# A change to a kernel

A Trainium2 kernel in Tile for eight cores. Each change is traced through the code before it is run; then its result is given, and at the end why.

## The reference

~~~python
import numpy as np
import jax
import jax.numpy as jnp
def _softmax(x, axis=-1):
    return jax.nn.softmax(x, axis=axis)
def _gelu(x):
    return jax.nn.gelu(x, approximate=True)
def _silu(x):
    return jax.nn.silu(x)
def _sigmoid(x):
    return jax.nn.sigmoid(x)
def _layernorm(x, axis=-1, eps=1e-05):
    m = jnp.mean(x, axis=axis, keepdims=True)
    v = jnp.var(x, axis=axis, keepdims=True)
    return (x - m) / jnp.sqrt(v + eps)
def _scatter_add(tgt, idx, src, axis=0):
    return tgt.at[idx].add(src)
def _segment_sum(src, seg, n):
    return jax.ops.segment_sum(src, seg, n)
kernel_name = 'mk_seq_postln_d1_jaxref_r4_e8e2b7'
def setup_float32(seed: int=0):
    np.random.seed(seed)
    _w = jnp.asarray
    def _L0_attn_setup():
        import jax, jax.numpy as jnp
        import numpy as np
        EMB = 256
        HEADS = 16
        HEADSIZE = EMB // HEADS
        EPS = 1e-05
        def _layernorm(x, g, b):
            m = jnp.mean(x, axis=-1, keepdims=True)
            v = jnp.mean((x - m) ** 2, axis=-1, keepdims=True)
            return (x - m) * jax.lax.rsqrt(v + EPS) * g + b
        key = jax.random.key(0)
        ks = jax.random.split(key, 6)
        B, T = (4, 512)
        s = 1.0 / np.sqrt(EMB)
        return {'x': jax.random.normal(ks[0], (B, T, EMB), dtype=jnp.float32), 'Wk': jax.random.normal(ks[1], (EMB, EMB), dtype=jnp.float32) * s, 'Wq': jax.random.normal(ks[2], (EMB, EMB), dtype=jnp.float32) * s, 'Wv': jax.random.normal(ks[3], (EMB, EMB), dtype=jnp.float32) * s, 'Wo': jax.random.normal(ks[4], (EMB, EMB), dtype=jnp.float32) * s, 'bo': jnp.zeros((EMB,), dtype=jnp.float32), 'kln_g': jnp.ones((HEADSIZE,), dtype=jnp.float32), 'kln_b': jnp.zeros((HEADSIZE,), dtype=jnp.float32), 'qln_g': jnp.ones((HEADSIZE,), dtype=jnp.float32), 'qln_b': jnp.zeros((HEADSIZE,), dtype=jnp.float32)}
    _L0_attn_in = _L0_attn_setup()
    def _L0_ffn_setup():
        import jax, jax.numpy as jnp
        import numpy as np
        B, T, D, E, FF, K = (4, 256, 256, 8, 512, 2)
        SINKHORN_ITERS = 3
        def _sinkhorn(log_alpha, iters=SINKHORN_ITERS):
            for _ in range(iters):
                log_alpha = log_alpha - jax.nn.logsumexp(log_alpha, axis=-1, keepdims=True)
                log_alpha = log_alpha - jax.nn.logsumexp(log_alpha, axis=-2, keepdims=True)
            gates = jnp.exp(log_alpha)
            return gates / (jnp.sum(gates, axis=-1, keepdims=True) + 1e-08)
        key = jax.random.key(0)
        ks = jax.random.split(key, 7)
        scale = 0.02
        return {'x': jax.random.normal(ks[0], (B, T, D), dtype=jnp.float32), 'router_w': jax.random.normal(ks[1], (E, D), dtype=jnp.float32) * scale, 'router_b': jnp.zeros((E,), dtype=jnp.float32), 'temperature': jnp.ones((1,), dtype=jnp.float32) * 0.5, 'wg': jax.random.normal(ks[2], (E, D, FF), dtype=jnp.float32) * scale, 'wp': jax.random.normal(ks[3], (E, D, FF), dtype=jnp.float32) * scale, 'wo': jax.random.normal(ks[4], (E, FF, D), dtype=jnp.float32) * scale}
    _L0_ffn_in = _L0_ffn_setup()
    _d = {'L0_attn_x': _L0_attn_in['x'], 'L0_attn_Wk': _L0_attn_in['Wk'], 'L0_attn_Wq': _L0_attn_in['Wq'], 'L0_attn_Wv': _L0_attn_in['Wv'], 'L0_attn_Wo': _L0_attn_in['Wo'], 'L0_attn_bo': _L0_attn_in['bo'], 'L0_attn_kln_g': _L0_attn_in['kln_g'], 'L0_attn_kln_b': _L0_attn_in['kln_b'], 'L0_attn_qln_g': _L0_attn_in['qln_g'], 'L0_attn_qln_b': _L0_attn_in['qln_b'], 'L0_ffn_router_w': _L0_ffn_in['router_w'], 'L0_ffn_router_b': _L0_ffn_in['router_b'], 'L0_ffn_temperature': _L0_ffn_in['temperature'], 'L0_ffn_wg': _L0_ffn_in['wg'], 'L0_ffn_wp': _L0_ffn_in['wp'], 'L0_ffn_wo': _L0_ffn_in['wo']}
    _x0 = _d['L0_attn_x']
    _d['L0_attn_x'] = jax.random.normal(jax.random.fold_in(jax.random.key(0), 1), (8, 512, 256), dtype=_x0.dtype)
    del _x0
    return _d
def reference_float32(L0_attn_x, L0_attn_Wk, L0_attn_Wq, L0_attn_Wv, L0_attn_Wo, L0_attn_bo, L0_attn_kln_g, L0_attn_kln_b, L0_attn_qln_g, L0_attn_qln_b, L0_ffn_router_w, L0_ffn_router_b, L0_ffn_temperature, L0_ffn_wg, L0_ffn_wp, L0_ffn_wo):
    def _L0_attn_ref(x, Wk, Wq, Wv, Wo, bo, kln_g, kln_b, qln_g, qln_b):
        import jax, jax.numpy as jnp
        import numpy as np
        EMB = 256
        HEADS = 16
        HEADSIZE = EMB // HEADS
        EPS = 1e-05
        def _layernorm(x, g, b):
            m = jnp.mean(x, axis=-1, keepdims=True)
            v = jnp.mean((x - m) ** 2, axis=-1, keepdims=True)
            return (x - m) * jax.lax.rsqrt(v + EPS) * g + b
        B, T, E = x.shape
        k = jnp.einsum('bte,fe->btf', x, Wk).reshape(B, T, HEADS, HEADSIZE)
        q = jnp.einsum('bte,fe->btf', x, Wq).reshape(B, T, HEADS, HEADSIZE)
        v = jnp.einsum('bte,fe->btf', x, Wv).reshape(B, T, HEADS, HEADSIZE)
        k = _layernorm(k, kln_g, kln_b)
        q = _layernorm(q, qln_g, qln_b)
        scale = E ** (-0.25)
        q = q * scale
        k = k * scale
        dot = jnp.einsum('bihd,bjhd->bhij', q, k)
        causal = jnp.triu(jnp.ones((T, T), dtype=bool), k=1)
        dot = jnp.where(causal, -jnp.inf, dot)
        att = jax.nn.softmax(dot, axis=-1)
        out = jnp.einsum('bhij,bjhd->bihd', att, v).reshape(B, T, E)
        return jnp.einsum('bte,fe->btf', out, Wo) + bo
    def _L0_ffn_ref(x, router_w, router_b, temperature, wg, wp, wo):
        import jax, jax.numpy as jnp
        import numpy as np
        B, T, D, E, FF, K = (4, 256, 256, 8, 512, 2)
        SINKHORN_ITERS = 3
        def _sinkhorn(log_alpha, iters=SINKHORN_ITERS):
            for _ in range(iters):
                log_alpha = log_alpha - jax.nn.logsumexp(log_alpha, axis=-1, keepdims=True)
                log_alpha = log_alpha - jax.nn.logsumexp(log_alpha, axis=-2, keepdims=True)
            gates = jnp.exp(log_alpha)
            return gates / (jnp.sum(gates, axis=-1, keepdims=True) + 1e-08)
        temp = jnp.maximum(temperature, 0.1)
        scores = (jnp.einsum('btd,ed->bte', x, router_w) + router_b) / temp
        gates = _sinkhorn(scores)
        topk_vals, topk_idx = jax.lax.top_k(gates, K)
        topk_gates = topk_vals / (jnp.sum(topk_vals, axis=-1, keepdims=True) + 1e-08)
        g = jax.nn.relu(jnp.einsum('btd,edf->btef', x, wg))
        p = jnp.einsum('btd,edf->btef', x, wp)
        all_out = jnp.einsum('btef,efd->bted', g * p, wo)
        gathered = jnp.take_along_axis(all_out, topk_idx[..., None], axis=2)
        expert_out = jnp.sum(gathered * topk_gates[..., None], axis=2)
        return x + expert_out
    x = L0_attn_x
    x = _layernorm(x + _L0_attn_ref(x, L0_attn_Wk, L0_attn_Wq, L0_attn_Wv, L0_attn_Wo, L0_attn_bo, L0_attn_kln_g, L0_attn_kln_b, L0_attn_qln_g, L0_attn_qln_b), axis=-1)
    x = _layernorm(x + _L0_ffn_ref(x, L0_ffn_router_w, L0_ffn_router_b, L0_ffn_temperature, L0_ffn_wg, L0_ffn_wp, L0_ffn_wo), axis=-1)
    return x
_drawn_inputs = setup_float32
def setup_float32(seed=0):
    import zlib
    import numpy as np
    out = dict(_drawn_inputs(seed))
    spreads = {'L0_attn_bo': (0.0, 0.1),
     'L0_attn_kln_g': (1.0, 0.6),
     'L0_attn_kln_b': (0.0, 0.8),
     'L0_attn_qln_g': (1.0, 0.6),
     'L0_attn_qln_b': (0.0, 0.8),
     'L0_ffn_router_b': (0.0, 0.8)}
    factors = {'L0_ffn_router_w': 5.449, 'L0_ffn_wg': 5.779, 'L0_ffn_wp': 4.774, 'L0_ffn_wo': 4.775}
    for name, (base, spread) in spreads.items():
        noise = np.random.default_rng([zlib.crc32(name.encode()), seed]).standard_normal(out[name].shape)
        drawn = base * np.exp(spread * noise) if base else spread * noise
        out[name] = jnp.asarray(drawn.astype(out[name].dtype))
    for name, factor in factors.items():
        out[name] = (out[name] * factor).astype(out[name].dtype)
    return out
def setup_inputs():
    return {k: jnp.asarray(v).astype(jnp.bfloat16) for k, v in setup_float32(0).items()}
def reference(**inputs):
    out = reference_float32(**{k: v.astype(jnp.float32) for k, v in inputs.items()})
    return jax.tree.map(lambda v: v.astype(jnp.bfloat16), out)
~~~

## The kernel

This version passes the check below.

~~~python
import concourse.bass as bass
import concourse.tile as tile
from concourse import mybir
from concourse.libnrt import PhysicalAddress, get_dma_mask_from_physical, logical_to_physical_core_id
F32 = mybir.dt.float32
BF = mybir.dt.bfloat16
I32 = mybir.dt.int32
ALU = mybir.AluOpType
ACTF = mybir.ActivationFunctionType
AX = mybir.AxisListType
EPS = 1e-5
EARLY, LATE = 4, 12
DENSE = 4
CAP = 112
S_LIMIT2 = 76.0 ** 2
def input_shard_spec():
    return {"L0_attn_x": (("core_a", "core_b", "hbm"), None, None)}
def kernel(tc, ins, outs):
    nc = tc.nc
    out = outs[0]
    x_d = ins["L0_attn_x"]
    with (
        tc.sbuf_pool(name="const", bufs=1) as cp,
        tc.sbuf_pool(name="wts", bufs=1) as wp_,
        tc.sbuf_pool(name="act", bufs=1) as ap_,
        tc.sbuf_pool(name="work", bufs=3) as wk,
        tc.psum_pool(name="ps_s", bufs=3) as ps_s,
        tc.psum_pool(name="ps_m", bufs=2) as ps_m,
        tc.psum_pool(name="ps_o", bufs=3) as ps_o,
    ):
        with tc.manual_schedule(engines={mybir.EngineType.PE, mybir.EngineType.DVE, mybir.EngineType.Activation, mybir.EngineType.Pool}):
            nc.scalar.preload_act_table_set("natural_log_exp_and_others")
            x_tok = ap_.tile([128, 4, 256], BF, name="x_tok")
            Wsb = {n: wp_.tile([128, 2, 256], BF, name=f"sb_{n}") for n in ("Wk", "Wq", "Wv", "Wo")}
            def load_w(eng, n):
                eng.dma_start(out=Wsb[n][:], in_=ins["L0_attn_" + n].rearrange("(b p) e -> p b e", p=128))
            p4 = cp.tile([16, 4], BF, name="p4")
            def load_p(eng, i):
                n = ("qln_g", "qln_b", "kln_g", "kln_b")[i]
                eng.dma_start(out=p4[:, i:i + 1], in_=ins["L0_attn_" + n].rearrange("(d o) -> d o", o=1))
            for hf in range(2):
                nc.sync.dma_start(out=x_tok[:, 2 * hf:2 * hf + 2], in_=x_d[0, 256 * hf:256 * hf + 256].rearrange("(b p) e -> p b e", p=128))
            load_w(nc.scalar, "Wk")
            load_w(nc.scalar, "Wq")
            load_p(nc.sync, 0)
            load_p(nc.sync, 1)
            load_p(nc.scalar, 2)
            load_p(nc.scalar, 3)
            load_w(nc.sync, "Wv")
            load_w(nc.sync, "Wo")
            rwb = cp.tile([8, 256], BF, name="rwb")
            nc.sync.dma_start(out=rwb[:], in_=ins["L0_ffn_router_w"][:, :])
            bo_b = cp.tile([128, 256], BF, name="bo_b")
            nc.sync.dma_start(out=bo_b[:], in_=ins["L0_attn_bo"][:].partition_broadcast(128))
            rb_b = cp.tile([128, 8], BF, name="rb_b")
            nc.sync.dma_start(out=rb_b[:], in_=ins["L0_ffn_router_b"][:].partition_broadcast(128))
            tmp_b = cp.tile([128, 1], BF, name="tmp_b")
            nc.sync.dma_start(out=tmp_b[:], in_=ins["L0_ffn_temperature"][:].partition_broadcast(128))
            wg = [wp_.tile([128, 2, 2, 512], BF, name=f"wg{h}") for h in range(4)]
            wpj = [wp_.tile([128, 2, 2, 512], BF, name=f"wpj{h}") for h in range(4)]
            wo = [wp_.tile([128, 2, 4, 256], BF, name=f"wo{h}") for h in range(4)]
            for h in range(4):
                e = slice(2 * h, 2 * h + 2)
                nc.sync.dma_start(out=wg[h][:], in_=ins["L0_ffn_wg"][e].rearrange("e (k p) f -> p e k f", p=128))
                nc.sync.dma_start(out=wpj[h][:], in_=ins["L0_ffn_wp"][e].rearrange("e (k p) f -> p e k f", p=128))
                nc.sync.dma_start(out=wo[h][:], in_=ins["L0_ffn_wo"][e].rearrange("e (k p) f -> p e k f", p=128))
            warm = cp.tile([128, 512], BF, name="warm")
            nc.vector.memset(warm[:], 0.0)
            ident = cp.tile([128, 128], BF, name="ident")
            nc.vector.memset(ident[:], 0.0)
            blk = cp.tile([128, 8, 16], BF, name="blk")
            nc.vector.memset(blk[:], 1.0 / 16)
            nc.gpsimd.affine_select(out=ident[:], in_=ident[:], compare_op=ALU.not_equal, fill=1.0, base=0, pattern=[[-1, 128]], channel_multiplier=1)
            nc.gpsimd.affine_select(out=blk[:], in_=blk[:], compare_op=ALU.is_ge, fill=0.0, base=0, pattern=[[-16, 8], [0, 16]], channel_multiplier=1)
            nc.gpsimd.affine_select(out=blk[:], in_=blk[:], compare_op=ALU.is_ge, fill=0.0, base=15, pattern=[[16, 8], [0, 16]], channel_multiplier=-1)
            blk2 = blk[:].rearrange("p a b -> p (a b)")
            epsc = cp.tile([128, 1], F32, name="epsc")
            nc.vector.memset(epsc[:], EPS)
            mhalf = cp.tile([128, 1], F32, name="mhalf")
            nc.vector.memset(mhalf[:], -0.5)
            va = ap_.tile([128, 4, 16, 17], BF, name="va")
            nc.vector.memset(va[:, :, :, 16:17], 1.0)
            onesf = cp.tile([128, 128], F32, name="onesf")
            nc.vector.memset(onesf[:], 1.0)
            cen = cp.tile([128, 128], BF, name="cen")
            nc.vector.tensor_tensor(out=cen[:], in0=ident[:], in1=blk2, op=ALU.subtract)
            r16 = cp.tile([16, 8, 16], BF, name="r16")
            nc.vector.tensor_copy(r16[:], ident[0:16, 0:16].unsqueeze(1).to_broadcast([16, 8, 16]))
            identf = cp.tile([128, 128], F32, name="identf")
            nc.gpsimd.tensor_copy(identf[:], ident[:])
            aTs = ap_.tile([128, 2, 512], BF, name="aTs")
            nc.gpsimd.memset(aTs[:], 0.0)
            def bank(pool, tag, name, dt=F32):
                return pool.tile([128, 512 if dt == F32 else 1024], dt, name=name, tag=tag)
            xT = ap_.tile([128, 2, 512], BF, name="xT")
            WT = {n: wp_.tile([128, 2, 256], BF, name=f"T_{n}") for n in Wsb}
            def warm_mm(n):
                pwarm = ps_o.tile([128, 512], F32, name="pwarm", tag="o")
                for _ in range(n):
                    nc.tensor.matmul(pwarm[:], lhsT=warm[:, 0:128], rhs=warm[:], start=True, stop=True, skip_group_check=True)
            warm_mm(5)
            def xT_part(k):
                pt = ps_o.tile([128, 512], BF, name="pt", tag="o") if k else ps_o.tile([128, 512], BF, name="pt", tag="o")
                for b in range(4):
                    nc.tensor.transpose(pt[:, b * 128:(b + 1) * 128], x_tok[:, b, k * 128:(k + 1) * 128], ident[:])
                (nc.scalar.copy if k else nc.vector.tensor_copy)(xT[:, k, :], pt[:])
            def wT_cen(n, pw):
                for k in range(2):
                    for fb in range(2):
                        nc.tensor.matmul(pw[:, k * 256 + fb * 128:k * 256 + fb * 128 + 128], lhsT=Wsb[n][:, fb, k * 128:(k + 1) * 128], rhs=cen[:], start=True, stop=True, skip_group_check=True)
                nc.vector.tensor_copy(WT[n][:, 0, :], pw[:, 0:256])
                nc.scalar.copy(WT[n][:, 1, :], pw[:, 256:512])
            def wT_plain(n, cp_eng):
                pw = bank(ps_o, "o", "pwb")[:, 0:256].bitcast(BF)
                for k in range(2):
                    for fb in range(2):
                        nc.tensor.transpose(pw[:, k * 256 + fb * 128:k * 256 + fb * 128 + 128], Wsb[n][:, fb, k * 128:(k + 1) * 128], ident[:])
                cp_eng(WT[n][:].rearrange("p k f -> p (k f)"), pw)
            kT = [ap_.tile([128, 512], BF, name=f"kT{c}") for c in range(2)]
            qm = [ap_.tile([128, 4, 8, 128], BF, name=f"qm{c}") for c in range(2)]
            nt = {}
            def qk_mm(n, c, pq):
                for k in range(2):
                    nc.tensor.matmul(pq, lhsT=WT[n][:, k, c * 128:(c + 1) * 128], rhs=xT[:, k, :], start=(k == 0), stop=(k == 1))
                sq = wk.tile([128, 512], BF, name="sq")
                nc.scalar.activation(sq[:], pq, ACTF.Square)
                nt[n, c] = [pq, sq]
            def qk_var(n, c, pv):
                nc.tensor.matmul(pv, lhsT=blk2, rhs=nt[n, c][1][:], start=True, stop=True)
                rs = wk.tile([128, 512], F32, name="rs", bufs=2)
                nc.scalar.activation(rs[:], pv, ACTF.Ln, bias=epsc[:])
                nc.scalar.activation(rs[:], rs[:], ACTF.Exp, scale=-0.5)
                nt[n, c].append(rs)
            def qk_mul(n, c):
                pq, _, rs = nt[n, c]
                qn = wk.tile([128, 512], BF, name="qn")
                nc.vector.tensor_tensor(out=qn[:], in0=pq, in1=rs[:], op=ALU.mult)
                nt[n, c].append(qn)
            def k_fin(c):
                nc.vector.tensor_scalar(out=kT[c][:], in0=nt["Wk", c][3][:], scalar1=gb[:, 2:3], scalar2=gb[:, 3:4], op0=ALU.mult, op1=ALU.add)
            def q_fin(c, heads, eng):
                qv = nt["Wq", c][3][:].rearrange("p (b i) -> p b i", b=4)
                for a in heads:
                    eng.tensor_scalar(out=qm[c][:, :, a, :], in0=qv, scalar1=sc[:, a:a + 1], scalar2=bs[:, a:a + 1], op0=ALU.mult, op1=ALU.add)
            def v_part(h, pv):
                for i in range(2):
                    b = 2 * h + i
                    for k in range(2):
                        nc.tensor.matmul(pv[:, i * 256:i * 256 + 256], lhsT=xT[:, k, b * 128:(b + 1) * 128], rhs=WT["Wv"][:, k, :], start=(k == 0), stop=(k == 1), skip_group_check=True)
                nc.scalar.copy(va[:, 2 * h:2 * h + 2, :, 0:16], pv.rearrange("p (b h d) -> p b h d", b=2, d=16))
            prow = cp.tile([1, 4, 16], BF, name="prow")
            for i, nm in enumerate(("qln_g", "kln_g", "qln_b", "kln_b")):
                nc.gpsimd.dma_start(out=prow[:, i, :], in_=ins["L0_attn_" + nm].rearrange("(o d) -> o d", o=1))
            gb = cp.tile([128, 4], F32, name="gb")
            sc = cp.tile([128, 8], F32, name="sc")
            bs = cp.tile([128, 8], F32, name="bs")
            wT_cen("Wk", bank(ps_s, "s", "pwk"))
            xT_part(0)
            xT_part(1)
            wT_cen("Wq", bank(ps_s, "s", "pwq"))
            qk_mm("Wq", 0, bank(ps_s, "s", "pq0")[:])
            qk_mm("Wk", 0, bank(ps_s, "s", "pk0")[:])
            pgb4 = bank(ps_o, "o", "pgb4")[:, 0:4]
            nc.tensor.matmul(pgb4, lhsT=r16[:].rearrange("p a d -> p (a d)"), rhs=p4[:], start=True, stop=True)
            nc.vector.tensor_copy(gb[:], pgb4)
            nc.vector.tensor_scalar(out=sc[:], in0=blk[:, :, 0], scalar1=gb[:, 0:1], scalar2=None, op0=ALU.mult)
            nc.vector.tensor_scalar(out=bs[:], in0=blk[:, :, 0], scalar1=gb[:, 1:2], scalar2=None, op0=ALU.mult)
            qk_var("Wq", 0, bank(ps_m, "m", "vq0")[:])
            wT_plain("Wv", nc.vector.tensor_copy)
            qk_var("Wk", 0, bank(ps_m, "m", "vk0")[:])
            qk_mm("Wq", 1, bank(ps_o, "o", "pq1")[:])
            qk_mm("Wk", 1, bank(ps_o, "o", "pk1")[:])
            wT_plain("Wo", nc.vector.tensor_copy)
            warm_mm(3)
            qk_mul("Wq", 0)
            q_fin(0, (0, 1), nc.vector)
            qk_mul("Wk", 0)
            k_fin(0)
            q_fin(0, (2, 3), nc.vector)
            qk_var("Wq", 1, bank(ps_m, "m", "vq1")[:])
            qk_var("Wk", 1, bank(ps_m, "m", "vk1")[:])
            warm_mm(3)
            q_fin(0, (4, 5), nc.gpsimd)
            q_fin(0, (6, 7), nc.vector)
            v_part(0, bank(ps_o, "o", "pv0")[:])
            qk_mul("Wq", 1)
            q_fin(1, (0, 1), nc.vector)
            qk_mul("Wk", 1)
            k_fin(1)
            q_fin(1, (5, 6, 7), nc.gpsimd)
            q_fin(1, (2, 3, 4), nc.vector)
            wr = cp.tile([128, 2, 2, 8], BF, name="wr")
            boT = cp.tile([128, 2, 128], BF, name="boT")
            rwTb = cp.tile([128, 2, 8], BF, name="rwTb")
            onesb = cp.tile([128, 128], BF, name="onesb")
            nc.gpsimd.memset(onesb[:], 1.0)
            itemp = cp.tile([128, 1], F32, name="itemp")
            nitemp = cp.tile([128, 1], F32, name="nitemp")
            rbt = cp.tile([128, 8], F32, name="rbt")
            srw = cp.tile([128, 8], F32, name="srw")
            def router_setup():
                prw = ps_m.tile([128, 2, 8], BF, name="prw", tag="m")
                for k in range(2):
                    nc.tensor.transpose(prw[:, k, :], rwb[:, k * 128:(k + 1) * 128], ident[0:8, 0:8])
                nc.vector.tensor_copy(rwTb[:], prw[:])
                pm = bank(ps_o, "o", "pwr")
                for f in range(2):
                    for k in range(2):
                        nc.tensor.matmul(pm[:, f * 8:f * 8 + 8], lhsT=Wsb["Wo"][:, k, f * 128:(f + 1) * 128], rhs=rwTb[:, k, :], start=(k == 0), stop=(k == 1), skip_group_check=True)
                pmv = pm[:, 0:16].rearrange("p (f e) -> p f e", f=2)
                nc.vector.tensor_copy(wr[:, 0], pmv)
                nc.vector.tensor_tensor(out=wr[:, 1], in0=pmv, in1=wr[:, 0], op=ALU.subtract)
                pbo = ps_o.tile([128, 2, 128], BF, name="pbo", tag="o")
                for k in range(2):
                    nc.tensor.transpose(pbo[:, k, :], bo_b[:, k * 128:(k + 1) * 128], ident[:])
                nc.vector.tensor_copy(boT[:], pbo[:])
                psr = ps_m.tile([128, 8], F32, name="psr", tag="m")
                for k in range(2):
                    nc.tensor.matmul(psr[:], lhsT=onesb[:], rhs=rwTb[:, k, :], start=(k == 0), stop=(k == 1))
                nc.vector.tensor_copy(srw[:], psr[:])
                nc.vector.tensor_scalar(out=itemp[:], in0=tmp_b[:], scalar1=0.1, scalar2=None, op0=ALU.max)
                nc.vector.reciprocal(itemp[:], itemp[:])
                nc.vector.tensor_scalar(out=nitemp[:], in0=itemp[:], scalar1=-1.0, scalar2=None, op0=ALU.mult)
                nc.vector.tensor_scalar(out=rbt[:], in0=rb_b[:], scalar1=itemp[:], scalar2=None, op0=ALU.mult)
            def v_late():
                v_part(1, bank(ps_o, "o", "pv1")[:])
            v_late()
            router_setup()
            triu = cp.tile([128, 128], BF, name="triu")
            nc.gpsimd.affine_select(out=triu[:], in_=onesb[:], compare_op=ALU.is_ge, fill=0.0, base=0, pattern=[[1, 128]], channel_multiplier=-1)
            iota = cp.tile([128, 128], BF, name="iota")
            pio = ps_m.tile([128, 128], F32, name="pio", tag="m")
            nc.tensor.matmul(pio[:], lhsT=onesb[:], rhs=triu[:], start=True, stop=True)
            nc.vector.tensor_copy(iota[:], pio[:])
            prs = cp.tile([1, 4, 16], F32, name="prs")
            nc.gpsimd.tensor_tensor(out=prs[:], in0=prow[:], in1=prow[:], op=ALU.mult)
            pm = cp.tile([1, 4], F32, name="pm")
            nc.vector.tensor_reduce(out=pm[:, 0:2], in_=prs[:, 0:2, :], axis=AX.X, op=ALU.max)
            nc.vector.tensor_reduce(out=pm[:, 2:4], in_=prs[:, 2:4, :], axis=AX.X, op=ALU.add)
            nc.vector.tensor_scalar(out=pm[:, 0:2], in0=pm[:, 0:2], scalar1=20.0, scalar2=None, op0=ALU.mult)
            nc.vector.scalar_tensor_tensor(out=pm[:, 0:2], in0=pm[:, 2:4], scalar=5.0, in1=pm[:, 0:2], op0=ALU.mult, op1=ALU.add)
            nc.vector.tensor_tensor(out=pm[:, 2:3], in0=pm[:, 0:1], in1=pm[:, 1:2], op=ALU.mult)
            bad0 = cp.tile([1, 1], F32, name="bad0")
            nc.vector.tensor_scalar(out=bad0[:], in0=pm[:, 2:3], scalar1=S_LIMIT2 * 256, scalar2=None, op0=ALU.is_ge)
        def rstd(mv):
            rs = wk.tile([128, 1], F32, name="bnrs")
            nc.scalar.activation(rs[:], mv[:, 1:2], ACTF.Ln, bias=epsc[:])
            nc.scalar.activation(rs[:], rs[:], ACTF.Exp, scale=-0.5)
            return rs
        x1b = ap_.tile([128, 4, 256], BF, name="x1b")
        x1T = ap_.tile([128, 2, 512], BF, name="x1T")
        la = ap_.tile([128, 4, 8], F32, name="la")
        cm = ap_.tile([8, 4], F32, name="cm")
        IBS = (1, 0, 2, 3)
        banks = [(ib, cg, j) for ib in IBS for cg in range(4) for j in range(ib, -1, -1)]
        Pt = {}
        def do_S(u):
            ib, cg, j = banks[u]
            c, hg = cg // 2, cg % 2
            st = bank(ps_s, "s", "st")
            P = wk.tile([128, 512], BF, name="P", tag="P", bufs=14)
            nc.tensor.matmul(st[:], lhsT=kT[c][:, j * 128:(j + 1) * 128], rhs=qm[c][:, ib, 4 * hg:4 * hg + 4, :], start=True, stop=True)
            nc.scalar.activation(P[:], st[:], ACTF.Exp)
            if j == ib:
                pv = P[:].rearrange("p (h i) -> p h i", i=128)
                nc.gpsimd.affine_select(out=pv, in_=pv, compare_op=ALU.is_ge, fill=0.0, base=0, pattern=[[0, 4], [1, 128]], channel_multiplier=-1)
            Pt[ib, cg, j] = P
        pob = {}
        def do_AV(ib, cg):
            if cg == 0:
                pob[ib] = bank(ps_o, "o", "pob")
            for a in range(4):
                h = 4 * cg + a
                for j in range(ib + 1):
                    nc.tensor.matmul(pob[ib][:, h * 17:h * 17 + 17], lhsT=Pt[ib, cg, j][:, a * 128:(a + 1) * 128], rhs=va[:, j, h, :], start=(j == 0), stop=(j == ib), skip_group_check=True)
        ch = {}
        def ch0(ib):
            pv = pob[ib][:, 0:272].rearrange("p (h d) -> p h d", d=17)
            rc = wk.tile([128, 16], F32, name="rc")
            nc.vector.reciprocal(rc[:], pv[:, :, 16])
            at = wk.tile([128, 16, 16], BF, name="at")
            nc.vector.tensor_tensor(out=at[:], in0=pv[:, :, 0:16], in1=rc[:].unsqueeze(2).to_broadcast([128, 16, 16]), op=ALU.mult)
            ch[ib, "at"] = at
        def ch1(ib):
            cs = slice(ib * 128, ib * 128 + 128)
            po = pob[ib]
            atv = ch[ib, "at"][:].rearrange("p h d -> p (h d)")
            pt = po[:, 256:384].bitcast(BF).rearrange("p (k t) -> p k t", k=2)
            for k in range(2):
                nc.tensor.transpose(pt[:, k], atv[:, k * 128:(k + 1) * 128], ident[:])
            aT = wk.tile([128, 2, 128], BF, name="aT")
            nc.vector.tensor_tensor(out=aT[:], in0=pt, in1=aTs[:, :, cs], op=ALU.add)
            ch[ib, "aT"] = aT
        def ch2(ib):
            cs = slice(ib * 128, ib * 128 + 128)
            po, aT = pob[ib], ch[ib, "aT"]
            nc.tensor.matmul(po[:, 0:256], lhsT=ident[:], rhs=x_tok[:, ib, :], start=True, stop=False, skip_group_check=True)
            nc.tensor.matmul(po[:, 0:256], lhsT=ident[:], rhs=bo_b[:], start=False, stop=False, skip_group_check=True)
            for f in range(2):
                nc.tensor.matmul(po[:, 0:256], lhsT=aT[:, f, :], rhs=WT["Wo"][:, f, :], start=False, stop=(f == 1), skip_group_check=True)
            pr = po[:, 384:392]
            parts = [(xT[:, k, cs], rwTb[:, k, :]) for k in range(2)] + [(boT[:, k, :], rwTb[:, k, :]) for k in range(2)]
            parts += [(aT[:, f, :], wr[:, i, f, :]) for f in range(2) for i in range(2)]
            for i, (l, r) in enumerate(parts):
                nc.tensor.matmul(pr, lhsT=l, rhs=r, start=(i == 0), stop=(i == len(parts) - 1), skip_group_check=True)
            st = wk.tile([128, 6], F32, name="bnst")
            nc.vector.bn_stats(out=st[:], in_=po[:, 0:256])
            mv = wk.tile([128, 2], F32, name="bnmv")
            nc.vector.bn_aggr(out=mv[:], in_=st[:])
            s0 = wk.tile([128, 8], F32, name="s0")
            nc.vector.scalar_tensor_tensor(out=s0[:], in0=srw[:], scalar=mv[:, 0:1], in1=pr, op0=ALU.mult, op1=ALU.subtract)
            rs = rstd(mv)
            ch[ib, "mv"], ch[ib, "rs"], ch[ib, "s0"] = mv, rs, s0
        def ch3(ib):
            mv, rs = ch[ib, "mv"], ch[ib, "rs"]
            nrs = wk.tile([128, 1], F32, name="nrs")
            nc.vector.tensor_tensor(out=nrs[:], in0=rs[:], in1=nitemp[:], op=ALU.mult)
            nc.vector.tensor_scalar(out=x1b[:, ib, :], in0=pob[ib][:, 0:256], scalar1=mv[:, 0:1], scalar2=rs[:], op0=ALU.subtract, op1=ALU.mult)
            s1 = wk.tile([128, 8], F32, name="s1")
            nc.vector.scalar_tensor_tensor(out=s1[:], in0=ch[ib, "s0"][:], scalar=nrs[:], in1=rbt[:], op0=ALU.mult, op1=ALU.add)
            mx = wk.tile([128, 1], F32, name="mx")
            nc.vector.tensor_reduce(out=mx[:], in_=s1[:], axis=AX.X, op=ALU.max, negate=True)
            ch[ib, "s1"], ch[ib, "mx"] = s1, mx
        def ch4(ib):
            cs = slice(ib * 128, ib * 128 + 128)
            ex = wk.tile([128, 8], F32, name="ex")
            es = wk.tile([128, 1], F32, name="es")
            nc.scalar.activation(ex[:], ch[ib, "s1"][:], ACTF.Exp, bias=ch[ib, "mx"][:], accum_out=es[:])
            nc.scalar.activation(es[:], es[:], ACTF.Ln)
            ch[ib, "es"] = es
            pt = pob[ib][:, 256:384].bitcast(BF).rearrange("p (k t) -> p k t", k=2)
            for k in range(2):
                nc.tensor.transpose(pt[:, k], x1b[:, ib, k * 128:(k + 1) * 128], ident[:])
            nc.vector.tensor_copy(x1T[:, :, cs], pt)
        def ch5(ib):
            nc.vector.tensor_scalar(out=la[:, ib, :], in0=ch[ib, "s1"][:], scalar1=ch[ib, "mx"][:], scalar2=ch[ib, "es"][:], op0=ALU.add, op1=ALU.subtract)
        def ch6(ib):
            pl = pob[ib][0:8, 0:128]
            nc.tensor.transpose(pl, la[:, ib, :], identf[:])
            nc.vector.tensor_reduce(out=cm[:, ib:ib + 1], in_=pl, axis=AX.X, op=ALU.max)
        def run_attention():
            todo = {}
            n = len(banks)
            CH = ((0, ch0), (2, ch1), (4, ch2), (6, ch3), (8, ch4), (9, ch5), (10, ch6))
            start, freed = -9, [0, 0, 0]
            for ib in IBS:
                for cg in range(4):
                    step = max(max(u for u in range(n) if banks[u][:2] == (ib, cg)) + 3, freed[-3])
                    todo.setdefault(step, []).append((do_AV, (ib, cg)))
                start = step + 1
                for i, f in CH:
                    todo.setdefault(start + i, []).append((f, (ib,)))
                freed.append(start + 11)
            for u in range(start + 11):
                if u < n:
                    do_S(u)
                for f, a in todo.get(u, ()):
                    f(*a)
        A = ap_.tile([128, 4, 8], F32, name="A")
        G = ap_.tile([128, 4, 8], BF, name="G")
        maskb = ap_.tile([128, 4, 8], BF, name="maskb")
        v8 = ap_.tile([128, 4, 8], F32, name="v8")
        def b48(ap):
            return ap.unsqueeze(2).to_broadcast([128, 4, 8])
        def sinkhorn():
            cmx = wk.tile([8, 1], F32, name="cmx")
            nc.vector.tensor_reduce(out=cmx[:], in_=cm[:], axis=AX.X, op=ALU.max)
            cmb = wk.tile([8, 128], F32, name="cmb")
            nc.vector.tensor_copy(cmb[:], cmx[:].to_broadcast([8, 128]))
            pc = ps_o.tile([128, 8], F32, name="pc", tag="o")
            nc.tensor.matmul(pc[:], lhsT=cmb[:], rhs=identf[0:8, 0:8], start=True, stop=True)
            nc.vector.tensor_tensor(out=la[:], in0=la[:], in1=pc[:].unsqueeze(1).to_broadcast([128, 4, 8]), op=ALU.subtract)
            nc.scalar.activation(A[:], la[:], ACTF.Exp)
            for it in range(3):
                if it > 0:
                    rs = wk.tile([128, 4], F32, name="rsum")
                    nc.vector.tensor_reduce(out=rs[:], in_=A[:], axis=AX.X, op=ALU.add)
                    nc.vector.reciprocal(rs[:], rs[:])
                    nc.vector.tensor_tensor(out=A[:], in0=A[:], in1=b48(rs[:]), op=ALU.mult)
                pcs = ps_o.tile([128, 4, 8], F32, name="pcs", tag="o")
                nc.tensor.matmul(pcs[:], lhsT=onesf[:], rhs=A[:], start=True, stop=True)
                c = wk.tile([128, 8], F32, name="c")
                nc.vector.tensor_reduce(out=c[:], in_=pcs[:].rearrange("p b e -> p e b"), axis=AX.X, op=ALU.add)
                nc.vector.reciprocal(c[:], c[:])
                nc.vector.tensor_tensor(out=A[:], in0=A[:], in1=c[:].unsqueeze(1).to_broadcast([128, 4, 8]), op=ALU.mult)
            for b in range(4):
                nc.vector.max(out=v8[:, b, :], in_=A[:, b, :])
            nc.vector.tensor_tensor(out=maskb[:], in0=A[:], in1=v8[:, :, 1:2].to_broadcast([128, 4, 8]), op=ALU.is_ge)
        def gates():
            s3 = wk.tile([128, 4], F32, name="s3")
            nc.vector.tensor_reduce(out=s3[:], in_=A[:], axis=AX.X, op=ALU.add)
            nc.vector.tensor_scalar(out=s3[:], in0=s3[:], scalar1=1e-8, scalar2=1e-8, op0=ALU.add, op1=ALU.mult)
            rden = wk.tile([128, 4], F32, name="rden")
            nc.vector.tensor_tensor(out=rden[:], in0=v8[:, :, 0], in1=v8[:, :, 1], op=ALU.add)
            nc.vector.tensor_tensor(out=rden[:], in0=rden[:], in1=s3[:], op=ALU.add)
            gt = wk.tile([128, 4, 8], F32, name="gt")
            nc.vector.reciprocal(rden[:], rden[:])
            nc.vector.tensor_tensor(out=gt[:], in0=A[:], in1=b48(rden[:]), op=ALU.mult)
            nc.vector.tensor_tensor(out=G[:], in0=gt[:], in1=maskb[:], op=ALU.mult)
        def layernorm(y, dst):
            st = wk.tile([128, 6], F32, name="bnst")
            nc.vector.bn_stats(out=st[:], in_=y[:])
            mv = wk.tile([128, 2], F32, name="bnmv")
            nc.vector.bn_aggr(out=mv[:], in_=st[:])
            rs = rstd(mv)
            nc.vector.tensor_scalar(out=dst, in0=y[:], scalar1=mv[:, 0:1], scalar2=rs[:], op0=ALU.subtract, op1=ALU.mult)
        ysb = ap_.tile([128, 4, DENSE, 256], BF, name="ysb")
        def ffn_mm(dst, w, e, rhs, n):
            for f in range(4):
                for k in range(2):
                    nc.tensor.matmul(dst[:, f * n:(f + 1) * n], lhsT=w[e // 2][:, e % 2, k, f * 128:(f + 1) * 128], rhs=rhs(k), start=(k == 0), stop=(k == 1), skip_group_check=True)
        def dense(b, e, late):
            pool, tag = (ps_s, "s") if late else (ps_m, "m")
            xr = lambda k: x1T[:, k, b * 128:b * 128 + 128]
            pg = bank(pool, tag, "pg")
            ffn_mm(pg, wg, e, xr, 128)
            rg = wk.tile([128, 512], BF, name="rg")
            pp = bank(pool, tag, "pp")
            ffn_mm(pp, wpj, e, xr, 128)
            h = wk.tile([128, 512], BF, name="h")
            if late:
                nc.scalar.activation(rg[:], pg[:], ACTF.Relu)
                pb = wk.tile([128, 512], BF, name="pb")
                nc.scalar.copy(pb[:], pp[:])
                nc.gpsimd.tensor_tensor(out=h[:], in0=rg[:], in1=pb[:], op=ALU.mult)
            else:
                nc.vector.tensor_scalar(out=rg[:], in0=pg[:], scalar1=0.0, scalar2=None, op0=ALU.max)
                nc.vector.tensor_tensor(out=h[:], in0=rg[:], in1=pp[:], op=ALU.mult)
            py = bank(ps_m, "m", "pyd")
            for f in range(4):
                nc.tensor.matmul(py[:, 0:256], lhsT=h[:, f * 128:(f + 1) * 128], rhs=wo[e // 2][:, e % 2, f, :], start=(f == 0), stop=(f == 3))
            return py[:, 0:256]
        def dense_store(b, e, late):
            py = dense(b, e, late)
            (nc.scalar.copy if late else nc.vector.tensor_copy)(ysb[:, b, e, :], py)
        NS = 8 - DENSE
        pos = ap_.tile([128, 4, NS], BF, name="pos")
        oneh = [ap_.tile([128, 2, NS, 128], BF, name=f"oneh{p}") for p in range(2)]
        gath = [ap_.tile([128, 2, NS, 128], BF, name=f"gath{p}") for p in range(2)]
        comb = [ap_.tile([128, 2, NS, 128], BF, name=f"comb{p}") for p in range(2)]
        diag = [ap_.tile([128, 2, DENSE, 128], BF, name=f"diag{p}") for p in range(2)]
        xs = [ap_.tile([128, 2, NS, CAP], BF, name=f"xs{p}") for p in range(2)]
        flag = cp.tile([128, 1], BF, name="flag")
        nc.gpsimd.memset(flag[:], 0.0)
        flags = cp.tile([128, 8, 1], BF, name="flags")
        anyflag = cp.tile([1, 1], I32, name="anyflag")
        def route():
            m = maskb[:, :, DENSE:8]
            pp = ps_o.tile([128, 4, NS], F32, name="ppos", tag="o")
            nc.tensor.matmul(pp[:], lhsT=triu[:], rhs=m, start=True, stop=False, skip_group_check=True)
            for p in range(2):
                nc.tensor.matmul(pp[:, 2 * p + 1, :], lhsT=onesb[:], rhs=maskb[:, 2 * p, DENSE:8], start=False, stop=True, skip_group_check=True)
            nc.vector.tensor_tensor(out=pos[:], in0=pp[:], in1=m, op=ALU.mult)
        def spread(t):
            return t.unsqueeze(3).to_broadcast([128, 2, t.shape[2], 128])
        def one_hot(p):
            nc.vector.tensor_tensor(out=oneh[p][:], in0=iota[:].unsqueeze(1).unsqueeze(1).to_broadcast([128, 2, NS, 128]), in1=spread(pos[:, 2 * p:2 * p + 2, :]), op=ALU.is_equal)
        def gather(p):
            for k in range(2):
                px = bank(ps_o, "o", "pxs")
                for i in range(2):
                    nc.tensor.matmul(px[:, 0:NS * CAP], lhsT=x1b[:, 2 * p + i, k * 128:(k + 1) * 128], rhs=oneh[p][:, i, :, 0:CAP], start=(i == 0), stop=(i == 1))
                (nc.vector.tensor_copy if k else nc.scalar.copy)(xs[p][:, k].rearrange("p e s -> p (e s)"), px[:, 0:NS * CAP])
        def gated(p):
            nc.vector.tensor_tensor(out=gath[p][:], in0=oneh[p][:], in1=spread(G[:, 2 * p:2 * p + 2, DENSE:8]), op=ALU.mult)
        def comb_t(p):
            for i in range(2):
                pt = ps_o.tile([128, NS, 128], BF, name="pcomb", tag="o")
                for e in range(NS):
                    nc.tensor.transpose(pt[:, e, :], gath[p][:, i, e, :], ident[:])
                (nc.vector.tensor_copy if i else nc.scalar.copy)(comb[p][:, i], pt[:])
        def diag_p(p):
            nc.vector.tensor_tensor(out=diag[p][:], in0=ident[:].unsqueeze(1).unsqueeze(1).to_broadcast([128, 2, DENSE, 128]), in1=spread(G[:, 2 * p:2 * p + 2, 0:DENSE]), op=ALU.mult)
        def make_flag():
            pn = ps_o.tile([128, 4, 8], F32, name="pn", tag="o")
            nc.tensor.matmul(pn[:], lhsT=onesb[:], rhs=maskb[:], start=True, stop=True)
            cn = wk.tile([1, 4, 8], F32, name="cn")
            nc.vector.tensor_copy(cn[:], pn[0:1])
            pc2 = wk.tile([1, 2, NS], F32, name="pc2")
            nc.vector.tensor_tensor(out=pc2[:], in0=cn[:, 0:4:2, DENSE:8], in1=cn[:, 1:4:2, DENSE:8], op=ALU.add)
            t = wk.tile([1, 4], F32, name="flt")
            nc.vector.tensor_reduce(out=t[:, 0:1], in_=pc2[:], axis=AX.XY, op=ALU.max)
            nc.vector.tensor_reduce(out=t[:, 1:2], in_=cn[:], axis=AX.XY, op=ALU.add)
            nc.vector.tensor_scalar(out=t[:, 0:1], in0=t[:, 0:1], scalar1=CAP + 0.5, scalar2=None, op0=ALU.is_ge)
            nc.vector.tensor_scalar(out=t[:, 1:2], in0=t[:, 1:2], scalar1=1024.0, scalar2=None, op0=ALU.not_equal)
            nc.vector.tensor_tensor(out=t[:, 0:1], in0=t[:, 0:1], in1=t[:, 1:2], op=ALU.max)
            nc.vector.tensor_tensor(out=flag[0:1], in0=t[:, 0:1], in1=bad0[:], op=ALU.max)
        def slow_attention():
            for ib in range(4):
                J = (ib + 1) * 128
                po = bank(ps_o, "o", "po_s")
                for h in range(16):
                    c, a = h // 8, h % 8
                    st = bank(ps_s, "s", "st_s")
                    nc.tensor.matmul(st[:, 0:J], lhsT=qm[c][:, ib, a, :], rhs=kT[c][:, 0:J], start=True, stop=True)
                    sf = wk.tile([128, 512], F32, name="sf", bufs=2)
                    nc.vector.tensor_copy(sf[:, 0:J], st[:, 0:J])
                    nc.gpsimd.affine_select(out=sf[:, J - 128:J], in_=sf[:, J - 128:J], compare_op=ALU.is_ge, fill=-3.0e38, base=0, pattern=[[-1, 128]], channel_multiplier=1)
                    nm = wk.tile([128, 2], F32, name="nm_s")
                    nc.vector.tensor_reduce(out=nm[:, 0:1], in_=sf[:, 0:J], axis=AX.X, op=ALU.max, negate=True)
                    pe = wk.tile([128, 512], BF, name="pe_s", bufs=2)
                    nc.scalar.activation(pe[:, 0:J], sf[:, 0:J], ACTF.Exp, bias=nm[:, 0:1], accum_out=nm[:, 1:2])
                    nc.vector.reciprocal(nm[:, 1:2], nm[:, 1:2])
                    nc.vector.tensor_scalar(out=pe[:, 0:J], in0=pe[:, 0:J], scalar1=nm[:, 1:2], scalar2=None, op0=ALU.mult)
                    pt = ps_o.tile([128, 4, 128], BF, name="pt_s", tag="o")
                    for j in range(ib + 1):
                        nc.tensor.transpose(pt[:, j, :], pe[:, j * 128:(j + 1) * 128], ident[:])
                    pT = wk.tile([128, 4, 128], BF, name="pT_s", bufs=2)
                    nc.vector.tensor_copy(pT[:, 0:ib + 1], pt[:, 0:ib + 1])
                    for j in range(ib + 1):
                        nc.tensor.matmul(po[:, h * 16:h * 16 + 16], lhsT=pT[:, j, :], rhs=va[:, j, h, 0:16], start=(j == 0), stop=(j == ib), skip_group_check=True)
                at = wk.tile([128, 256], BF, name="at_s", bufs=1)
                nc.vector.tensor_copy(at[:], po[:, 0:256])
                pt = ps_o.tile([128, 4, 128], BF, name="pt_s", tag="o")
                for k in range(2):
                    nc.tensor.transpose(pt[:, k, :], at[:, k * 128:(k + 1) * 128], ident[:])
                nc.vector.tensor_copy(aTs[:, :, ib * 128:(ib + 1) * 128], pt[:, 0:2])
        def exact_mask():
            io8 = wk.tile([128, 8], F32, name="io8", bufs=1)
            nc.vector.tensor_scalar(out=io8[:], in0=iota[:, 0:8], scalar1=1.0, scalar2=None, op0=ALU.subtract)
            ix = wk.tile([128, 8], mybir.dt.uint32, name="ix", bufs=2)
            ixf = wk.tile([128, 4, 8], F32, name="ixf", bufs=1)
            for b in range(4):
                nc.vector.max_index(out=ix[:], in_max=v8[:, b, :], in_values=A[:, b, :])
                nc.vector.tensor_copy(ixf[:, b, :], ix[:])
            m2 = wk.tile([128, 2, 4, 8], F32, name="m2", bufs=1)
            for i in range(2):
                nc.vector.tensor_tensor(out=m2[:, i], in0=io8[:].unsqueeze(1).to_broadcast([128, 4, 8]), in1=ixf[:, :, i:i + 1].to_broadcast([128, 4, 8]), op=ALU.is_equal)
            nc.vector.tensor_tensor(out=maskb[:], in0=m2[:, 0], in1=m2[:, 1], op=ALU.max)
        def general_path():
            slow_attention()
            for c in range(2):
                nc.vector.memset(kT[c][:], 0.0)
            nc.vector.memset(va[:, :, :, 0:16], 0.0)
            run_attention()
            sinkhorn()
            exact_mask()
            gates()
            for b in range(4):
                y = wk.tile([128, 256], F32, name="ya", bufs=2)
                nc.vector.tensor_scalar(out=y[:], in0=x1b[:, b, :], scalar1=2.0, scalar2=None, op0=ALU.mult)
                for e in range(8):
                    py = dense(b, e, False)
                    nc.vector.scalar_tensor_tensor(out=y[:], in0=py, scalar=G[:, b, e:e + 1], in1=y[:], op0=ALU.mult, op1=ALU.add)
                layernorm(y, fin[b][:])
        hz = [ap_.tile([128, 4, 128], BF, name=f"hz{i}") for i in range(3)]
        for t in hz:
            nc.gpsimd.memset(t[:, :, CAP:128], 0.0)
        nh = [0]
        ysp = [ap_.tile([128, NS, 256], BF, name=f"ysp{p}") for p in range(2)]
        def sparse_gp(p, e):
            xr = lambda k: xs[p][:, k, e, :]
            pg = bank(ps_s, "s", "sg")
            ffn_mm(pg, wg, DENSE + e, xr, CAP)
            pp = bank(ps_s, "s", "sp")
            ffn_mm(pp, wpj, DENSE + e, xr, CAP)
            rg = wk.tile([128, 4 * CAP], BF, name="srg")
            nc.scalar.activation(rg[:], pg[:, 0:4 * CAP], ACTF.Relu)
            h = hz[nh[0] % 3]
            nh[0] += 1
            nc.vector.tensor_tensor(out=h[:, :, 0:CAP], in0=rg[:].rearrange("p (f s) -> p f s", f=4), in1=pp[:, 0:4 * CAP].rearrange("p (f s) -> p f s", f=4), op=ALU.mult)
            return h
        def sparse_down(p, e, h):
            py = bank(ps_o, "o", "sy")
            for f in range(4):
                nc.tensor.matmul(py[:, 0:256], lhsT=h[:, f, :], rhs=wo[(DENSE + e) // 2][:, e % 2, f, :], start=(f == 0), stop=(f == 3))
            nc.scalar.copy(ysp[p][:, e, :], py[:, 0:256])
        fin = [ap_.tile([128, 256], BF, name=f"fin{b}") for b in range(4)]
        every = [ap_.tile([128, 8, 256], BF, name=f"every{b}") for b in range(4)]
        def acc_dense(b):
            acc = bank(ps_m, "m", "acc")
            for e in range(DENSE):
                nc.tensor.matmul(acc[:, 0:256], lhsT=diag[b // 2][:, b % 2, e, :], rhs=ysb[:, b, e, :], start=(e == 0), stop=False)
            return acc
        def acc_sparse(b, acc, es):
            for e in es:
                nc.tensor.matmul(acc[:, 0:256], lhsT=comb[b // 2][:, b % 2, e, :], rhs=ysp[b // 2][:, e, :], start=False, stop=(e == NS - 1))
        run_attention()
        sinkhorn()
        route()
        one_hot(0)
        gather(0)
        one_hot(1)
        gather(1)
        gates()
        make_flag()
        gated(0)
        comb_t(0)
        diag_p(0)
        gated(1)
        comb_t(1)
        diag_p(1)
        units = [(b, e) for b in IBS for e in range(DENSE)]
        def send(cc, b, src, dst):
            cc.remote_dma_broadcast_einops(dst[:], src[:], remote_sem=cc.sems[b], repeat="R p f -> S p R f")
        def store(b):
            nc.sync.dma_start(out=out[:, b * 128:(b + 1) * 128, :].rearrange("r p e -> p r e"), in_=every[b][:])
        groups = [list(range(8))]
        with tc.collective(replica_groups=groups, shared_outs=[t[:] for t in every] + [flags[:]], sems=5) as cc:
            send(cc, 4, flag, flags)
            for i, (b, e) in enumerate(units[:EARLY + LATE]):
                dense_store(b, e, i >= EARLY)
            for p in range(2):
                hh = [sparse_gp(p, 0)]
                for e in range(NS):
                    if e + 1 < NS:
                        hh.append(sparse_gp(p, e + 1))
                    sparse_down(p, e, hh[e])
                if p == 0:
                    for b, e in units[EARLY + LATE:]:
                        dense_store(b, e, False)
                for b in (2 * p, 2 * p + 1):
                    acc = acc_dense(b)
                    acc_sparse(b, acc, range(NS))
                    y = wk.tile([128, 256], F32, name="y2")
                    nc.vector.scalar_tensor_tensor(out=y[:], in0=x1b[:, b, :], scalar=2.0, in1=acc[:, 0:256], op0=ALU.mult, op1=ALU.add)
                    layernorm(y, fin[b][:])
                if p == 0:
                    cc.wait_inc(cc.sems[4], 16, acquire=[flags[:]])
                    nc.vector.tensor_reduce(out=anyflag[:], in_=flags[0:1, :, 0], axis=AX.X, op=ALU.max)
            for arm in tc.SwitchCoreId([mybir.EngineType.Pool, mybir.EngineType.SP]):
                rank = arm.logical % 8
                phys = [logical_to_physical_core_id(arm.logical - rank + r, arm.node_id_4, trn_type="TRN2") for r in range(8)]
                masks = [get_dma_mask_from_physical(p, phys[0]) for p in phys]
                to = PhysicalAddress.from_phys(phys[0])
                for b in range(4):
                    cc.remote_dma(every[b][:, rank, :], fin[b][:], remote_sem=cc.sems[b], pid=to.pnc, routing_id=to.rid, dma_engine_mask=masks[rank])
                    if rank == 0:
                        cc.wait_inc(cc.sems[b], sum(m.bit_count() for m in masks), acquire=[every[b][:]])
                        store(b)
        rv = nc.values_load(anyflag[0:1, 0:1], min_val=0, max_val=1, skip_runtime_bounds_check_because="the flags are results of comparisons, 0 or 1")
        with tc.If(rv > 0):
            general_path()
            with tc.collective(replica_groups=groups, shared_outs=[t[:] for t in every], sems=4) as cc:
                for b in range(4):
                    send(cc, b, fin[b], every[b])
                for b in range(4):
                    cc.wait_inc(cc.sems[b], 16, acquire=[every[b][:]])
                    store(b)
~~~

## The check

Each version is built for the chip and then run in the instruction-level simulator with its race detector on. The run must end, and the outputs must be finite and agree with the reference within bounds. A version can fail by a data race, a semaphore race, a deadlock, NaN or inf, wrong values, a read of memory that it has not written, or a refusal by the build. The simulator fills memory that was never written with NaN and refuses most reads of bytes that still belong to an earlier tile. Tile gives a tile its slot at its first write; tiles of one tag take their slots in the order in which the code first writes them, while other ready work may be reordered; a deadlock over slots is found when the kernel is built.

## Change 1, to the kernel above

~~~diff
--- before.py
+++ after.py
@@ -9,8 +9,8 @@
 ACTF = mybir.ActivationFunctionType
 AX = mybir.AxisListType
 EPS = 1e-5
-EARLY, LATE = 4, 12
-DENSE = 4
+EARLY, LATE = 4, 8
+DENSE = 3
 CAP = 112
 S_LIMIT2 = 76.0 ** 2
 def input_shard_spec():
@@ -457,12 +457,14 @@
             nc.vector.tensor_tensor(out=oneh[p][:], in0=iota[:].unsqueeze(1).unsqueeze(1).to_broadcast([128, 2, NS, 128]), in1=spread(pos[:, 2 * p:2 * p + 2, :]), op=ALU.is_equal)
         def gather(p):
             for k in range(2):
-                px = bank(ps_o, "o", "pxs")
-                for i in range(2):
-                    nc.tensor.matmul(px[:, 0:NS * CAP], lhsT=x1b[:, 2 * p + i, k * 128:(k + 1) * 128], rhs=oneh[p][:, i, :, 0:CAP], start=(i == 0), stop=(i == 1))
-                (nc.vector.tensor_copy if k else nc.scalar.copy)(xs[p][:, k].rearrange("p e s -> p (e s)"), px[:, 0:NS * CAP])
+                for lo, hi in ((0, NS // 2), (NS // 2, NS)):
+                    px = bank(ps_o, "o", "pxs")
+                    w = (hi - lo) * CAP
+                    for i in range(2):
+                        nc.tensor.matmul(px[:, 0:w], lhsT=x1b[:, 2 * p + i, k * 128:(k + 1) * 128], rhs=oneh[p][:, i, lo:hi, 0:CAP], start=(i == 0), stop=(i == 1))
+                    (nc.vector.tensor_copy if k else nc.scalar.copy)(xs[p][:, k, lo:hi].rearrange("p e s -> p (e s)"), px[:, 0:w])
         def gated(p):
-            nc.vector.tensor_tensor(out=gath[p][:], in0=oneh[p][:], in1=spread(G[:, 2 * p:2 * p + 2, DENSE:8]), op=ALU.mult)
+            nc.gpsimd.tensor_tensor(out=gath[p][:], in0=oneh[p][:], in1=spread(G[:, 2 * p:2 * p + 2, DENSE:8]), op=ALU.mult)
         def comb_t(p):
             for i in range(2):
                 pt = ps_o.tile([128, NS, 128], BF, name="pcomb", tag="o")
@@ -470,7 +472,7 @@
                     nc.tensor.transpose(pt[:, e, :], gath[p][:, i, e, :], ident[:])
                 (nc.vector.tensor_copy if i else nc.scalar.copy)(comb[p][:, i], pt[:])
         def diag_p(p):
-            nc.vector.tensor_tensor(out=diag[p][:], in0=ident[:].unsqueeze(1).unsqueeze(1).to_broadcast([128, 2, DENSE, 128]), in1=spread(G[:, 2 * p:2 * p + 2, 0:DENSE]), op=ALU.mult)
+            nc.gpsimd.tensor_tensor(out=diag[p][:], in0=ident[:].unsqueeze(1).unsqueeze(1).to_broadcast([128, 2, DENSE, 128]), in1=spread(G[:, 2 * p:2 * p + 2, 0:DENSE]), op=ALU.mult)
         def make_flag():
             pn = ps_o.tile([128, 4, 8], F32, name="pn", tag="o")
             nc.tensor.matmul(pn[:], lhsT=onesb[:], rhs=maskb[:], start=True, stop=True)
@@ -563,7 +565,7 @@
         def sparse_down(p, e, h):
             py = bank(ps_o, "o", "sy")
             for f in range(4):
-                nc.tensor.matmul(py[:, 0:256], lhsT=h[:, f, :], rhs=wo[(DENSE + e) // 2][:, e % 2, f, :], start=(f == 0), stop=(f == 3))
+                nc.tensor.matmul(py[:, 0:256], lhsT=h[:, f, :], rhs=wo[(DENSE + e) // 2][:, (DENSE + e) % 2, f, :], start=(f == 0), stop=(f == 3))
             nc.scalar.copy(ysp[p][:, e, :], py[:, 0:256])
         fin = [ap_.tile([128, 256], BF, name=f"fin{b}") for b in range(4)]
         every = [ap_.tile([128, 8, 256], BF, name=f"every{b}") for b in range(4)]
@@ -583,13 +585,13 @@
         one_hot(1)
         gather(1)
         gates()
-        make_flag()
         gated(0)
-        comb_t(0)
         diag_p(0)
         gated(1)
+        diag_p(1)
+        comb_t(0)
         comb_t(1)
-        diag_p(1)
+        make_flag()
         units = [(b, e) for b in IBS for e in range(DENSE)]
         def send(cc, b, src, dst):
             cc.remote_dma_broadcast_einops(dst[:], src[:], remote_sem=cc.sems[b], repeat="R p f -> S p R f")
~~~

### Trace

1. Hunks in order.
   - Constants: `EARLY, LATE = 4, 8`, `DENSE = 3`. So `NS = 8 - DENSE` becomes 5, which together with `DENSE` reshapes `ysb`, `pos`, `oneh`, `gath`, `comb`, `diag`, `xs`, `ysp` and `pc2`.
   - `gather`: each k now runs two chunks `(0, NS // 2), (NS // 2, NS)`, each with its own `px` bank of tag "o".
   - `gated` and `diag_p`: `nc.vector` becomes `nc.gpsimd`.
   - `sparse_down`: second index of `wo` becomes `(DENSE + e) % 2`.
   - Tail order: `gated(0)`, `diag_p(0)`, `gated(1)`, `diag_p(1)`, `comb_t(0)`, `comb_t(1)`, `make_flag()`.

2. Dense units. `units` has 4*3 = 12 entries and `EARLY + LATE` = 12, so the first loop covers all of them and `units[EARLY + LATE:]` is empty at p = 0. Is every `ysb[:, b, e, :]` written before `acc_dense(b)`? For b in (1, 0, 2, 3), e = 0..2 are all stored, and `acc_dense` reads `range(DENSE)` = 0..2. The fourth plane no longer exists and nothing reads it.

3. Expert weights. Does the sparse side now name expert 3 correctly everywhere?
   - For e = 0, `ffn_mm(pg, wg, DENSE + e, ...)` takes `w[3 // 2][:, 3 % 2]` = `wg[1][:, 1]`, and `wpj` likewise.
   - `sparse_down` takes `wo[1][:, 1]` through the new index. The old `e % 2` would have given plane 0 here, because 3 is odd.
   - Middle e = 2: expert 5, pair 2, plane 1. Last e = 4: expert 7, pair 3, plane 1. All indices stay within four pairs of two planes.

4. `gather` in numbers. NS*CAP = 560 would exceed a 512-column bank, hence the split: 2 // 5 is not the cut but 5 // 2 = 2, giving chunks (0,2) and (2,5). Widths are 224 and 336 fp32 columns, at most 1344 bytes of a 2 KiB bank. The rhs `oneh[p][:, i, lo:hi, 0:CAP]` has 2*112 or 3*112 columns, equal to `w`. The destination `xs[p][:, k, lo:hi]` is contiguous over e and s, so the flattening is valid. The chunks together write all five experts before `sparse_gp` reads `xs[p][:, k, e, :]`. Each `px` is a single open group in its own bank: i = 0 starts it and i = 1 stops it.

5. Other PSUM shapes. `pcomb` is 5*128 bf16 = 1280 bytes, one bank. Its transposes write 128 two-byte columns at multiples of 256 bytes, the even aligned unit-step form that the Trainium skill's PSUM page says lands correctly. `ppos` is 20 fp32 columns. `triu` seeds all 20, then the two following matmuls add to blocks 1 and 3 only, which is the rank across a pair of blocks. The pools still hold 3 + 2 + 3 = 8 banks.

6. Could the changed order starve slots of tag "o"? Four `px` per two gathers, four `pcomb`, then one `pn`, each released by its own single copy to SBUF. No copy needs a later "o" tile. `comb_t(0)` needs `gath[0]`, whose inputs `oneh[0]` and `G` need no "o" slot that comes later. No cycle appears.

7. GpSimd operands. `gath`, `oneh`, `G`, `diag` and `ident` are SBUF bf16, so the ban on PSUM is not touched. The patterns have three free dims: (2, 5, 128) with `G` at steps 8, 1, 0, and (2, 3, 128) with `ident` at steps 0, 0, 1. The three 3-D patterns of the tensor_tensor layout hold these. `G[:, :, 3:8]` starts 6 bytes in, a multiple of 2, which the SBUF page's alignment rule accepts. Partition ranges are all 0..127, so each Q7 core reads only its own partitions.

8. Cross-engine order for the moved work. `oneh` and `G` come from VectorE, then GpSimd reads them, then TensorE reads `gath` and `diag`. All are tile accesses, so Tile derives the waits. No explicit semaphore was removed. `gates()` still precedes `gated(0)`.

9. `make_flag` moved later. Its output `flag` is read by `send(cc, 4, flag, flags)`, which still follows it in the code. `pc2` is [1, 2, 5], matching `cn[:, 0:4:2, DENSE:8]`. Expert 3's count is now tested as well, so an overflow past 112 raises the flag and takes `general_path`, which computes all eight experts with `dense`, independent of NS.

10. `hz` rotation. There are 10 `sparse_gp` calls: slots 0,1,2,0,1 and then 2,0,1,2,0. `sparse_gp(p, 3)` rewrites slot 0 after `sparse_down(p, 0)` in code order, so the old reader is ordered ahead. At p = 1, e = 0 takes slot 2, last read by `sparse_down(0, 2)`. Columns 112..127 stay zero, so the 128-row product is defined. `acc_sparse` stops at e = 4 = NS - 1.

11. Space, in bytes per partition.
   - const: about 6400.
   - wts: 8192 + 49152 = 57344.
   - act: 87136, including `ysb` 6144, `oneh`+`gath`+`comb` 15360, `diag` 3072, `xs` 4480, `ysp` 5120, `every` 16384.
   - work: about 58080, including `P` 14336.
   - Sum 208960 against about 208 KiB: about 3,900 spare. Growth is about 2 KB. It fits unless the builder reserves several KiB more, which no printed line shows.

12. Values. `pos` and `iota` are integers at most 256, exact in bf16. `gath` is 0 or the gate value, and `diag` likewise, so changing engine alters nothing material.

13. Weighing. No fault was found. The riskiest new access is the odd split of experts at 3, where `wo` must be indexed by the absolute expert; `(DENSE + e) % 2` closes it. The thin SBUF margin and the GpSimd broadcast form are the remaining doubts. The forecast is that the version passes.

Verdict before the run: it passes the check (chance of passing: 88 in 100).

### Result

The version passed the check.

## Why change 1 passed

A near version gave wrong values:

~~~text
AssertionError: relative error 9.999041e-01 > 2e-2
assert 0.9999041047798631 < 0.02
~~~

From that version to this one:

~~~diff
--- before.py
+++ after.py
@@ -465,5 +465,5 @@
                     (nc.vector.tensor_copy if k else nc.scalar.copy)(xs[p][:, k, lo:hi].rearrange("p e s -> p (e s)"), px[:, 0:w])
         def gated(p):
-            nc.vector.tensor_tensor(out=gath[p][:], in0=oneh[p][:], in1=spread(G[:, 2 * p:2 * p + 2, DENSE:8]), op=ALU.mult)
+            nc.gpsimd.tensor_tensor(out=gath[p][:], in0=oneh[p][:], in1=spread(G[:, 2 * p:2 * p + 2, DENSE:8]), op=ALU.mult)
         def comb_t(p):
             for i in range(2):
@@ -473,5 +473,5 @@
                 (nc.vector.tensor_copy if i else nc.scalar.copy)(comb[p][:, i], pt[:])
         def diag_p(p):
-            nc.vector.tensor_tensor(out=diag[p][:], in0=ident[:].unsqueeze(1).unsqueeze(1).to_broadcast([128, 2, DENSE, 128]), in1=spread(G[:, 2 * p:2 * p + 2, 0:DENSE]), op=ALU.mult)
+            nc.gpsimd.tensor_tensor(out=diag[p][:], in0=ident[:].unsqueeze(1).unsqueeze(1).to_broadcast([128, 2, DENSE, 128]), in1=spread(G[:, 2 * p:2 * p + 2, 0:DENSE]), op=ALU.mult)
         def make_flag():
             pn = ps_o.tile([128, 4, 8], F32, name="pn", tag="o")
@@ -566,5 +566,5 @@
             py = bank(ps_o, "o", "sy")
             for f in range(4):
-                nc.tensor.matmul(py[:, 0:256], lhsT=h[:, f, :], rhs=wo[(DENSE + e) // 2][:, e % 2, f, :], start=(f == 0), stop=(f == 3))
+                nc.tensor.matmul(py[:, 0:256], lhsT=h[:, f, :], rhs=wo[(DENSE + e) // 2][:, (DENSE + e) % 2, f, :], start=(f == 0), stop=(f == 3))
             nc.scalar.copy(ysp[p][:, e, :], py[:, 0:256])
         fin = [ap_.tile([128, 256], BF, name=f"fin{b}") for b in range(4)]
@@ -586,11 +586,11 @@
         gather(1)
         gates()
-        make_flag()
         gated(0)
-        comb_t(0)
         diag_p(0)
         gated(1)
+        diag_p(1)
+        comb_t(0)
         comb_t(1)
-        diag_p(1)
+        make_flag()
         units = [(b, e) for b in IBS for e in range(DENSE)]
         def send(cc, b, src, dst):
~~~

The place most easily broken is the choice of expert weights after `DENSE` becomes odd. In the code `wo` holds two experts per tile, so expert x is at `wo[x // 2][:, x % 2]`, with x absolute.

With `DENSE = 3` the sparse experts are 3 to 7. `ffn_mm` receives `DENSE + e`, so `wg` and `wpj` are right. In `sparse_down` the tile index was already absolute, and `(DENSE + e) % 2` now makes the plane absolute too: `wo[1][:, 1]`, `wo[2][:, 0]`, `wo[2][:, 1]`, `wo[3][:, 0]`, `wo[3][:, 1]`.

The near version kept `e % 2`, which gives planes 0, 1, 0, 1, 0. All five sparse experts then take their pair partner's down projection: 2, 5, 4, 7, 6 instead of 3, 4, 5, 6, 7. Every index is in range and every byte written, so the only sign is finite wrong values, `relative error 9.999041e-01 > 2e-2`.

The message names no line. The other differing lines move the same products to GpSimd and reorder independent calls, which leaves the values alone. In the kernel before, `DENSE = 4` was even, so `(4 + e) % 2` equals `e % 2`. The rule comes from the code.

On a chip. No chip run of this version is shown, and a pass in the simulator leaves that open.

The trace in hindsight. The forecast was right. Step 3 decided it: it derived the absolute expert index and said what the old `e % 2` would select.

Step 6 is false in "Four `px` per two gathers": each gather has 2 values of k and 2 chunks, so two gathers make 8. Step 10 is false in "`sparse_gp(p, 3)` rewrites slot 0" at p = 1: that is the ninth call, index 8, and it takes slot 2.

Step 11 recounts to 208960 bytes with about 3,900 spare, and the pass settles that it builds. The pass also settles, for the build and simulator only, the GpSimd broadcast operands doubted in step 13.

To carry over. When a split point between two groups of experts changes parity, recheck every index that mixes a group-relative number with tiles packing two experts each; both the tile and the plane must come from the absolute expert.
